# A change to a kernel

A Trainium2 kernel in raw Bass. Each change is traced through the code before it is run; then its result is given, and at the end why.

## The inputs

From the reference program:

~~~python
kernel_name = 'mk_seq_preln_d1_jaxref_r8_8e9254'
~~~

The reference program's inputs, by name, type and shape:

~~~text
L0_attn_hidden_states: float32 [16, 256, 256]
L0_attn_Wq: float32 [256, 256]
L0_attn_Wk: float32 [256, 256]
L0_attn_Wv: float32 [256, 256]
L0_attn_Wo: float32 [256, 256]
L0_attn_gamma: float32 [16]
L0_attn_beta: float32 [16]
L0_ffn_gate_w: float32 [64, 256]
L0_ffn_gate_up_proj: float32 [64, 256, 192]
L0_ffn_down_proj: float32 [64, 96, 256]
L0_ffn_shared_gate_w: float32 [192, 256]
L0_ffn_shared_up_w: float32 [192, 256]
L0_ffn_shared_down_w: float32 [256, 192]
~~~

## The kernel

This version passes the check below. Parts that the changes do not touch are left out, as marked.

~~~python
from contextlib import ExitStack
import numpy as np
import concourse.bass as bass
from concourse import mybir
F32, F16, BF16 = mybir.dt.float32, mybir.dt.float16, mybir.dt.bfloat16
I32, U32 = mybir.dt.int32, mybir.dt.uint32
ALU = mybir.AluOpType
ACT = mybir.ActivationFunctionType
AX = mybir.AxisListType.X
P = 128
NB, T, H = 16, 256, 256
NT = NB * T
HEADS, D = 16, 16
E, K, CAP = 64, 6, 64
I2 = 96
EPS = 1e-5
PAIRS = E // 2
ROW = H + E
ROWS = NT + P
U = 8
C_ID, C_BLK, C_TRI, C_ONE = 0, 128, 160, 288
C_DIAG, C_IOTA, C_P1, C_DUMP, C_HALF = 416, 432, 440, 441, 449
C_N = 453
def constants():
    c = np.zeros((P, C_N), np.float32)
    p = np.arange(P)
    c[:, C_ID:C_ID + P] = np.eye(P)
    for i in range(8):
        c[16 * i:16 * i + 16, C_BLK + i] = 1.0 / D
    c[:, C_TRI:C_TRI + P] = p[:, None] < p[None, :]
    c[:, C_ONE:C_ONE + P] = 1.0
    c[:, C_DIAG:C_DIAG + 16] = (p[:, None] // 8) == np.arange(16)
    c[:, C_IOTA:C_IOTA + 8] = np.arange(8)
    c[:, C_P1] = p + 1
    c[:, C_DUMP:C_DUMP + 8] = NT + 1 + (p[:, None] % 16) * 8 + np.arange(8)
    low = p < 64
    c[:, C_HALF] = low
    c[:, C_HALF + 1] = np.where(low, 0, NT + p)
    c[:, C_HALF + 2] = ~low
    c[:, C_HALF + 3] = np.where(low, NT + p, 0)
    return c
class Step:
    def __init__(self, n, parity):
        self.n, self.parity = n, parity
    def batch(self, offset):
        return self.n + offset, (self.parity + offset) % 2
def need(eng, sem, count):
    if isinstance(count, int) and count <= 0:
        return
    eng.wait_ge(sem, count)
def plain_wait(eng, ready, *counts):
    counts = [c for c in counts if not isinstance(c, int)]
    if counts:
        for c in counts:
            eng.to_reg(c)
        eng.wait_ge(ready, 1)
def block_kernel(nc, x, wq, wk, wv, wo, gamma, beta, wg, wgu, wdn, wsg, wsu, wsd, const, out):
    with ExitStack() as ctx:
        def sb(name, shape, dt=F32):
            return ctx.enter_context(nc.sbuf_tensor(name, shape, dt))
        sems = {}
        def sem(name):
            if name not in sems:
                sems[name] = ctx.enter_context(nc.semaphore(name))
            return sems[name]
        def dram(name, shape, dt=F32):
            return nc.dram_tensor(name, shape, dt, kind="Internal").ap()
        q_stack_d = [dram(f"q_stack_d{i}", (HEADS * 4 * D, T), F16) for i in range(2)]
        k_stack_d = [dram(f"k_stack_d{i}", (HEADS * 4 * D, T), F16) for i in range(2)]
        rows_d = dram("rows_d", (ROWS, ROW))
        acc_d = [dram(f"acc_d{i}", (ROWS, H)) for i in range(2)]
        table_d = dram("table_d", (E * CAP,))
        bank = [ctx.enter_context(nc.psum_tensor(f"bank{i}", [P, 512], F32)) for i in range(8)]
        S_BANK, O_BANK, G_BANK = bank[0:4], bank[4], bank[5:8]
        cst = sb("cst", [P, C_N])
        ident = cst[:, C_ID:C_ID + P]
# ... lines 77 to 79 left out
        x_all = sb("x_all", [P, 2 * NB, H])
# ... lines 81 to 116 left out
        a_sq = sb("a_sq", [P, 8, 384])
# ... lines 118 to 142 left out
        before = [sb(f"before{i}", [P, E], BF16) for i in range(2)]
        both = sb("both", [P, E], BF16)
# ... lines 145 to 156 left out
        tab_u = sb("tab_u", [P, 4, 8])
        tab_r = sb("tab_r", [PAIRS, P])
        slot_tok = sb("slot_tok", [P, PAIRS], U32)
        slot_a = sb("slot_a", [P, PAIRS], U32)
        slot_b = sb("slot_b", [P, PAIRS], U32)
        idx_g = sb("idx_g", [P, U], U32)
        idx_a = sb("idx_a", [P, U], U32)
        idx_b = sb("idx_b", [P, U], U32)
        zero = sb("zero", [P, ROW])
        w_gu = [sb(f"w_gu{i}", [P, 2, 2, 2 * I2]) for i in range(U)]
        w_dn = [sb(f"w_dn{i}", [I2, 2, H]) for i in range(U)]
        spare = a_sq[:].rearrange("p s m -> p (s m)")
        g_x = [spare[:, ROW * i:ROW * i + ROW] for i in range(4)]
        g_xt = [spare[:, 4 * ROW + H * i:4 * ROW + H * i + H].rearrange("p (c s) -> p c s", c=2) for i in range(2)]
        e_o = [spare[:, 4 * ROW + 2 * H + H * i:4 * ROW + 3 * H + H * i] for i in range(4)]
        e_th = [sb(f"e_th{i}", [P, I2]) for i in range(2)]
        e_t1 = [sb(f"e_t1{i}", [P, I2]) for i in range(2)]
        e_h = [sb(f"e_h{i}", [P, I2]) for i in range(2)]
        e_ht = [sb(f"e_ht{i}", [I2, P]) for i in range(2)]
        f_a = [x_all[:, 4 * i:4 * i + 4, :] for i in range(2)]
        f_b = [x_all[:, 8 + 4 * i:12 + 4 * i, :] for i in range(2)]
        x_d = x.rearrange("b (t p) h -> b p t h", p=P)
        out_d = out.rearrange("b (t p) h -> (b t) p h", p=P)
        rows_t = rows_d[0:NT, :].rearrange("(b t p) h -> b p t h", t=2, p=P)
        acc0_t = acc_d[0][0:NT, :].rearrange("(b t p) h -> b p t h", t=2, p=P)
        def pairs_of_blocks(ap):
            return ap.rearrange("p (s d) -> p s d", d=D)
        USES = ["xtr", "pos", "otr0", "otr1", "q", "k", "ontr", "var", "wo", "vtr", "v",
                "x2tr", "sg", "su", "gate", "so", "cmp0", "cmp1"]
        STAGE = {"xtr": 1, "q": 1, "k": 1, "var": 1, "vtr": 1, "v": 1, "otr0": -1, "otr1": -1, "ontr": -1,
                 "wo": -1, "x2tr": -2, "sg": -2, "su": -2, "gate": -2, "so": -2, "pos": -3, "cmp0": -3, "cmp1": -3}
        def g_bank(use):
            return G_BANK[USES.index(use) % 3]
        def active(s, offset):
            return not isinstance(s.n, int) or 0 <= s.n + offset < NB
        def bank_free(pe, s, use):
            i = USES.index(use)
            for back in range(1, 7):
                j = i - 3 * back
                prev, steps = USES[j % 18], (0 if j >= 0 else 1)
                b = s.n - steps + STAGE[prev]
                if isinstance(b, int) and not 0 <= b < NB:
                    continue
                pe.wait_ge(sem(prev + "_read"), b + 1)
                return
        block = ctx.enter_context(nc.Block())
        def pipeline(eng, body, first=-2):
            for n in range(first, 4):
                body(Step(n, n % 2))
            with eng.Fori(2, 6) as i:
                body(Step(2 * i, 0))
                body(Step(2 * i + 1, 1))
            for n in range(12, NB + 3):
                body(Step(n, n % 2))
        def load_expert(sp, pair, u):
            sp.dma_start(w_gu[u][:], wgu[bass.ds(2 * pair, 2)].rearrange("e (c p) m -> p e c m", p=P)).then_inc(sem(f"w_expert{u}"), 16)
            sp.dma_start(w_dn[u][:], wdn[bass.ds(2 * pair, 2)].rearrange("e p h -> p e h")).then_inc(sem(f"w_expert{u}"), 16)
        def load_sum(sp, j, u):
            for a, f in ((0, f_a), (1, f_b)):
                src = acc_d[a][0:NT, :].rearrange("(j t p) h -> j p t h", t=4, p=P)
                sp.dma_start(f[u], src[bass.ds(j, 1)].rearrange("o p t h -> p (o t) h")).then_inc(sem(f"sum_in{u}"), 16)
        def store_sum(sp, j, u):
            dst = out.rearrange("b (t p) h -> (b t) p h", p=P).rearrange("(j t) p h -> j p t h", t=4)
            sp.dma_start(dst[bass.ds(j, 1)].rearrange("o p t h -> p (o t) h"), f_a[u]).then_inc(sem("sum_out"), 16)
        @block.sync
        def _(sp):
            sp.dma_start(cst[:], const).then_inc(sem("const_in"), 16)
            sp.dma_start(gb[:, 0, :], gamma.rearrange("(o d) -> o d", o=1).to_broadcast([P, D])).then_inc(sem("w_in"), 16)
            sp.dma_start(gb[:, 1, :], beta.rearrange("(o d) -> o d", o=1).to_broadcast([P, D])).then_inc(sem("w_in"), 16)
# ... lines 226 to 228 left out
            for b in range(2):
                sp.dma_start(x_all[:, 2 * b:2 * b + 2, :], x_d[b]).then_inc(sem(f"x_in{b}"), 16)
            sp.dma_start(x_all[:, 4:6, :], x_d[2]).then_inc(sem("x_in"), 16)
            sp.dma_start(wo_s[:], wo.rearrange("(c p) m -> p c m", p=P)).then_inc(sem("w_in"), 16)
            for i, (w, m) in enumerate(((wsg, 192), (wsu, 192), (wg, 64))):
                sp.dma_start(s_raw[:, :, 192 * i:192 * i + m],
                             w.rearrange("(c p) m -> p c m", p=P)).then_inc(sem("w_in"), 16)
            sp.dma_start(wsd_s[:], wsd.rearrange("(m p) h -> p m h", p=I2)).then_inc(sem("w_in"), 16)
            sp.wait_ge(sem("zeroed"), 1)
            sp.dma_start(rows_d[NT:ROWS, :], zero[:]).then_inc(sem("zero_out"), 16)
            sp.dma_start(acc_d[0][NT:ROWS, :], zero[:, 0:H]).then_inc(sem("zero_out"), 16)
            for i in range(ROWS // P):
                sp.dma_start(acc_d[1][i * P:(i + 1) * P, :], zero[:, 0:H]).then_inc(sem("zero_out"), 16)
            for i in range(U):
                load_expert(sp, i, i)
            def body(s):
                if active(s, 3) and not (isinstance(s.n, int) and s.n < 0):
                    b, _p = s.batch(3)
                    sp.wait_ge(sem("x_in"), 16 * (s.n + 1))
                    sp.dma_start(x_all[:, bass.ds(2 * b, 2), :],
                                 x_d[bass.ds(b, 1)].rearrange("o p t h -> p (o t) h")).then_inc(sem("x_in"), 16)
                if active(s, -3):
                    b, p = s.batch(-3)
                    sp.wait_ge(sem("so_read"), b + 1)
                    sp.dma_start(acc0_t[bass.ds(b, 1)].rearrange("o p t h -> p (o t) h"), y[p][:]).then_inc(sem("y_out"), 16)
                    sp.wait_ge(sem("row"), b + 1)
                    sp.dma_start(rows_t[bass.ds(b, 1)].rearrange("o p t h -> p (o t) h"), row[p][:]).then_inc(sem("row_out"), 16)
                if active(s, 1):
                    b, p = s.batch(1)
                    plain_wait(sp, sem("ready"), 32 * (b - 1))
                    need(sp, sem("stack_in"), 32 * (b - 1))
                    for name, src, dst, order in (("q", q_hl, q_stack_d, (0, 0, 1, 1)), ("k", k_hl, k_stack_d, (0, 1, 0, 1))):
                        sp.wait_ge(sem(name + "_read"), b + 1)
                        for r, part in enumerate(order):
                            for c in range(2):
                                d4 = dst[p].rearrange("(h r d) t -> r h d t", h=HEADS, r=4)
                                sp.dma_start(d4[r, 8 * c:8 * c + 8], src[p][:, part, c, :]).then_inc(sem("stack_out"), 16)
                    sp.wait_ge(sem("stack_out"), 256 * (b + 1))
                    need(sp, sem("score7"), b - 1)
                    sp.dma_start(q_st[p][:], q_stack_d[p].rearrange("(g q) t -> q g t", q=P)).then_inc(sem("stack_in"), 16)
                    sp.dma_start(k_st[p][:], k_stack_d[p].rearrange("(g q) t -> q g t", q=P)).then_inc(sem("stack_in"), 16)
# ... lines 270 to 272 left out
            sp.wait_ge(sem("table_out"), 16)
            sp.dma_start(tab_r[:], table_d.rearrange("(g p) -> g p", p=P)).then_inc(sem("table_in"), 16)
            with sp.Fori(0, PAIRS // U - 1) as i:
                for u in range(U):
                    plain_wait(sp, sem("ready"), U * i + u + 1)
                    need(sp, sem("e_down"), U * i + u + 1)
                    load_expert(sp, U * i + U + u, u)
            sp.wait_ge(sem("added_a"), 16 * PAIRS)
            sp.wait_ge(sem("added_b"), 16 * PAIRS)
            load_sum(sp, 0, 0)
            load_sum(sp, 1, 1)
            with sp.Fori(0, 3) as i:
                for u in range(2):
                    sp.wait_ge(sem("summed"), 2 * i + u + 1)
                    store_sum(sp, 2 * i + u, u)
                    sp.wait_ge(sem("sum_out"), 16 * (2 * i + u + 1))
                    load_sum(sp, 2 * i + u + 2, u)
            for j in (6, 7):
                sp.wait_ge(sem("summed"), j + 1)
                store_sum(sp, j, j % 2)
            sp.wait_ge(sem("sum_out"), 128)
            sp.wait_ge(sem("zero_out"), 16 * (2 + ROWS // P))
        @block.tensor
        def _(pe):
            def split3(o, w, xx, first, last):
                pe.matmul(o, w[0], xx[0], start=first, stop=False)
                pe.matmul(o, w[1], xx[0], start=False, stop=False)
                return pe.matmul(o, w[0], xx[1], start=False, stop=last)
            def scores(s, g):
# ... lines 302 to 304 left out
                for h in range(4 * g, 4 * g + 4):
# ... lines 306 to 313 left out
                    if h % 2:
                        mm.then_inc(sem(f"score{h // 2}"), 1)
            def values(s, g):
                b, p = s.batch(0)
# ... lines 318 to 332 left out
            def transposes(s, use, src, after):
                bank_free(pe, s, use)
                pe.wait_ge(*after)
                o = g_bank(use)
                for c in range(2):
                    for t in range(2):
                        tr = pe.transpose(o[:, 256 * c + 128 * t:256 * c + 128 * t + 128], src[:, t, 128 * c:128 * c + 128], ident)
                tr.then_inc(sem(use), 1)
# ... lines 341 to 351 left out
            def body(s):
# ... lines 353 to 361 left out
                    pe.wait_ge(sem("before"), b + 1)
# ... lines 363 to 452 left out
                if active(s, -2):
# ... lines 454 to 456 left out
                    for t in range(2):
                        for m in range(2):
                            mm = pe.matmul(g_bank("so")[:, 256 * t:256 * t + 256], hs[:, m, 128 * t:128 * t + 128],
                                           wsd_s[:, m, :], start=m == 0, stop=m == 1)
                    mm.then_inc(sem("so"), 1)
                if active(s, -3):
                    b, p = s.batch(-3)
                    for half in range(2):
# ... lines 465 to 467 left out
                        for gr in range(2):
                            ex16 = slice(32 * half + 16 * gr, 32 * half + 16 * gr + 16)
                            for t in range(2):
                                mm = pe.matmul(g_bank(use)[:, 256 * gr:256 * gr + 256],
                                               hi_hot[:, t, ex16, :].rearrange("p e a -> p (e a)"),
                                               tok_hot[:, t, ex16, :, :].rearrange("p e w b -> p (e w b)"),
                                               start=t == 0, stop=t == 1)
                        mm.then_inc(sem(use), 1)
            pe.wait_ge(sem("const_in"), 16)
            pe.wait_ge(sem("w_ready"), 2)
            pe.wait_ge(sem("w_in"), 16 * 10)
            pipeline(pe, body)
            def gather_t(i, pair, u):
                pe.wait_ge(sem(f"gathered{u % 4}"), 16 * (2 * i + u // 4 + 1))
                need(pe, sem("g_xt"), pair - 1)
                o = bank[u % 2]
                for c in range(2):
                    tr = pe.transpose(o[:, 128 * c:128 * c + 128], g_x[u % 4][:, 128 * c:128 * c + 128], ident)
                tr.then_inc(sem("gtr"), 1)
            def gate_up(i, pair, u):
                pe.wait_ge(sem("g_xt"), pair + 1)
                pe.wait_ge(sem(f"w_expert{u}"), 32 * (i + 1))
                need(pe, sem("e_h"), pair - 1)
                o = bank[2 + u % 2]
                for c in range(2):
                    for e in range(2):
                        mm = pe.matmul(o[64 * e:64 * e + 64, 0:2 * I2], g_xt[u % 2][:, c, 64 * e:64 * e + 64], w_gu[u][:, e, c, :],
                                       start=c == 0, stop=c == 1, tile_position=(0, 64 * e), skip_group_check=True)
                mm.then_inc(sem("gu"), 1)
            def hidden_t(pair, u):
                pe.wait_ge(sem("e_h"), pair + 1)
                need(pe, sem("e_ht"), pair - 1)
                pe.transpose(bank[4 + u % 2][0:I2, 0:P], e_h[u % 2][:], ident).then_inc(sem("htr"), 1)
            def down(i, pair, u):
                pe.wait_ge(sem("e_ht"), pair + 1)
                pe.wait_ge(sem(f"w_expert{u}"), 32 * (i + 1))
                need(pe, sem("e_o"), pair - 1)
                o = bank[6 + u % 2]
                for e in range(2):
                    mm = pe.matmul(o[64 * e:64 * e + 64, 0:H], e_ht[u % 2][:, 64 * e:64 * e + 64], w_dn[u][:, e, :],
                                   start=True, stop=True, tile_position=(0, 64 * e), skip_group_check=True)
                mm.then_inc(sem("e_down"), 1)
            def experts(i):
                for u in range(U):
                    pair = U * i + u
                    gather_t(i, pair, u)
                    gate_up(i, pair, u)
                    hidden_t(pair, u)
                    down(i, pair, u)
            pe.wait_ge(sem("o_read1"), NB)
            pe.wait_ge(sem("cmp0_read"), NB)
            pe.wait_ge(sem("cmp1_read"), NB)
            pe.wait_ge(sem("pos_read"), NB)
            pe.wait_ge(sem("table_in"), 16)
            pe.transpose(bank[0][:, 0:PAIRS], tab_r[:], ident[0:PAIRS, 0:PAIRS]).then_inc(sem("table_t"), 1)
            pe.wait_ge(sem("slots"), 3)
            experts(0)
            with pe.Fori(1, PAIRS // U) as i:
                experts(i)
        @block.scalar
        def _(act):
            def squares(s, pair):
                b, p = s.batch(0)
                act.wait_ge(sem(f"score{pair}"), b + 1)
                need(act, sem(f"value{(pair // 2 - 2) % 4}"), b + 1 if pair >= 4 else b)
                for h in (2 * pair, 2 * pair + 1):
                    sq = act.activation(a_sq[:, h % 8, :], S_BANK[h % 4][:, 0:384], ACT.Square)
                sq.then_inc(sem(f"square{pair}"), 1)
            def out_copy(s, half):
                b, p = s.batch(0)
                act.wait_ge(sem(f"value{2 * half + 1}"), b + 1)
                if half == 0:
                    need(act, sem("otr1"), b)
                act.copy(o_t[:, 2 * half:2 * half + 2, :].rearrange("p g t -> p (g t)"), O_BANK[:]).then_inc(sem(f"o_read{half}"), 1)
            def flat(ap):
                return ap.rearrange("p c t -> p (c t)")
            def body(s):
# ... lines 545 to 581 left out
                if active(s, -2):
                    b, p = s.batch(-2)
                    act.wait_ge(sem("x2tr"), b + 1)
                    need(act, sem("gate"), b)
                    act.copy(flat(x2_hi[:]), g_bank("x2tr")[:]).then_inc(sem("x2_hi"), 1)
                    act.wait_ge(sem("sg"), b + 1)
                    need(act, sem("sg_read"), b)
                    act.activation(th[:], g_bank("sg")[0:I2, :], ACT.Tanh, scale=0.5).then_inc(sem("th"), 1)
                    act.wait_ge(sem("gneg"), b + 1)
                    need(act, sem("chosen"), b)
# ... lines 592 to 596 left out
                if active(s, 0):
                    out_copy(s, 1)
            act.wait_ge(sem("ready"), 1)
            pipeline(act, body)
            def experts(i):
                for u in range(U):
                    pair = U * i + u
                    act.wait_ge(sem("gtr"), pair + 1)
                    need(act, sem("gu"), pair - 1)
                    act.copy(g_xt[u % 2].rearrange("p c s -> p (c s)"), bank[u % 2][:, 0:256]).then_inc(sem("g_xt"), 1)
                    act.wait_ge(sem("gu"), pair + 1)
                    need(act, sem("e_t1"), pair - 1)
                    act.activation(e_th[u % 2][:], bank[2 + u % 2][:, 0:I2], ACT.Tanh, scale=0.5).then_inc(sem("e_th"), 1)
                    act.wait_ge(sem("htr"), pair + 1)
                    need(act, sem("e_down"), pair - 1)
                    act.copy(e_ht[u % 2][:], bank[4 + u % 2][0:I2, 0:P]).then_inc(sem("e_ht"), 1)
            experts(0)
            with act.Fori(1, PAIRS // U) as i:
                experts(i)
        @block.gpsimd
        def _(pool):
            pool.memset(zero[:], 0.0).then_inc(sem("zeroed"), 1)
            def masks(s, pair):
                b, p = s.batch(0)
                plain_wait(pool, sem("ready"), b + 1)
                need(pool, sem(f"square{pair}"), b + 1)
                h = 2 * pair % 8
                a = a_sq[:, h:h + 2, 0:2 * P]
                m = pool.affine_select(out=a, in_=a, pattern=[[0, 2], [0, 2], [1, P]], compare_op=ALU.is_ge, fill=0.0,
                                       base=0, channel_multiplier=-1)
                if pair % 2:
                    m.then_inc(sem(f"masked{pair // 2}"), 1)
            def body(s):
                if active(s, 2):
                    b, p = s.batch(2)
                    pool.wait_ge(sem("ve1"), b + 1)
                    need(pool, sem("xn"), b)
                    pool.tensor_tensor(rs1[:], ve1[:], mhalf[:], ALU.pow).then_inc(sem("rs1"), 1)
                if active(s, 0):
                    for pair in range(6):
                        masks(s, pair)
                if active(s, -1):
                    b, p = s.batch(-1)
                    pool.wait_ge(sem("ve2"), b + 1)
                    need(pool, sem("x2n"), b)
                    pool.tensor_tensor(rs2[:], ve2[:], mhalf[:], ALU.pow).then_inc(sem("rs2"), 1)
                if active(s, 0):
                    for pair in range(6, 8):
                        masks(s, pair)
            pool.wait_ge(sem("ready"), 1)
            pipeline(pool, body)
            pool.wait_ge(sem("slots"), 3)
            pool.wait_ge(sem("row_out"), 16 * NB)
            pool.wait_ge(sem("y_out"), 16 * NB)
            pool.wait_ge(sem("zero_out"), 16 * (2 + ROWS // P))
            def gather(pair, u, col):
                plain_wait(pool, sem("ready"), pair - 3)
                need(pool, sem("e_h"), pair - 3)
                need(pool, sem("gtr"), pair - 3)
                pool.indirect_dma_start(out=g_x[u % 4], out_offset=None, in_=rows_d[:, :],
                                        in_offset=bass.IndirectOffsetOnAxis(ap=col, axis=0)).then_inc(sem(f"gathered{u % 4}"), 16)
            def scatter(pair, u):
                plain_wait(pool, sem("ready"), pair + 1, 16 * pair)
                pool.wait_ge(sem("e_o"), pair + 1)
                for name, idx, dst in (("added_a", idx_a, acc_d[0]), ("added_b", idx_b, acc_d[1])):
                    plain_wait(pool, sem("ready"), 16 * pair)
                    need(pool, sem(name), 16 * pair)
                    pool.indirect_dma_start(out=dst[:, :], out_offset=bass.IndirectOffsetOnAxis(ap=idx[:, u:u + 1], axis=0),
                                            in_=e_o[u % 4], in_offset=None, compute_op=ALU.add).then_inc(sem(name), 16)
            def experts(i):
                if not isinstance(i, int):
                    pool.wait_ge(sem("added_a"), 16 * U * i)
                    pool.wait_ge(sem("added_b"), 16 * U * i)
                for j, (dst, src) in enumerate(((idx_g, slot_tok), (idx_a, slot_a), (idx_b, slot_b))):
                    pool.tensor_copy(dst[:], src[:, bass.ds(U * i, U)]).then_inc(sem("idx"), 1)
                pool.wait_ge(sem("idx"), 3 * i + 3)
                for u in range(3):
                    gather(U * i + u, u, idx_g[:, u:u + 1])
                for u in range(U):
                    if u + 3 < U:
                        gather(U * i + u + 3, u + 3, idx_g[:, u + 3:u + 4])
                    scatter(U * i + u, u)
            experts(0)
            with pool.Fori(1, PAIRS // U) as i:
                experts(i)
        @block.vector
        def _(dve):
            done = [0]
            def chain(ins):
                done[0] += 1
                ins.then_inc(sem("setup"), 1)
                dve.wait_ge(sem("setup"), done[0])
# ... lines 689 to 701 left out
            chain(dve.memset(b_mean[:], 0.0))
            dve.memset(b_c[:], 0.0).then_inc(sem("ready"), 1)
            dve.wait_ge(sem("ready"), 1)
            def ln1(b, p, x_pair):
# ... lines 706 to 708 left out
                plain_wait(dve, sem("ready"), b + 1)
# ... lines 710 to 716 left out
            def ln1_apply(b, p, x_pair):
                dve.wait_ge(sem("rs1"), b + 1)
                need(dve, sem("xtr"), b - 1)
                for t in range(2):
                    n = dve.tensor_scalar(xn[p][:, t, :], x_pair[:, t, :], mv1[:, t, 0:1], rs1[:, t:t + 1], ALU.subtract, ALU.mult)
                n.then_inc(sem("xn"), 1)
            def flat(ap):
                return ap.rearrange("p c t -> p (c t)")
# ... lines 725 to 731 left out
                dve.tensor_tensor(both[:], chosen[p][:, 0, :], chosen[p][:, 1, :], ALU.add).then_inc(sem("both"), 1)
                dve.wait_ge(sem("both"), b + 1)
                dve.tensor_tensor(before[1 - p][:], before[p][:], both[:], ALU.add).then_inc(sem("before"), 1)
# ... lines 735 to 755 left out
            def low_part(b, use, hi_sem, hi, lo, after_sem):
                dve.wait_ge(sem(hi_sem), b + 1)
                dve.tensor_tensor(lo, g_bank(use)[:], hi, ALU.subtract).then_inc(sem(after_sem), 1)
# ... lines 759 to 765 left out
                        plain_wait(dve, sem("ready"), 16 * (b - 1))
# ... lines 767 to 808 left out
                    plain_wait(dve, sem("ready"), b + 1)
# ... lines 810 to 813 left out
                    plain_wait(dve, sem("ready"), b + 1)
# ... lines 815 to 877 left out
                    plain_wait(dve, sem("ready"), b + 1)
# ... lines 879 to 886 left out
                    need(dve, sem("y_out"), 16 * (b - 1))
# ... lines 888 to 912 left out
            for hi, lo, raw in ((w_hi, w_lo, w_raw), (s_hi, s_lo, s_raw)):
                fl = lambda a: a[:].rearrange("p c m -> p (c m)")
                chain(dve.tensor_copy(fl(hi), fl(raw)))
                dve.tensor_tensor(fl(lo), fl(raw), fl(hi), ALU.subtract).then_inc(sem("w_ready"), 1)
            dve.wait_ge(sem("w_ready"), 2)
            dve.memset(both[:], 0.0).then_inc(sem("before"), 1)
# ... lines 919 to 927 left out
            chain(dve.tensor_tensor(tab_t[:], tab_t[:], tab_e[:], ALU.add))
            dve.tensor_scalar(tab_u[:], tab_t[:], -1.0, None, ALU.add).then_inc(sem("tab_u"), 1)
            dve.wait_ge(sem("table_t"), 1)
            dve.tensor_copy(slot_tok[:], bank[0][:, 0:PAIRS]).then_inc(sem("slots"), 1)
            for i, dst in enumerate((slot_a, slot_b)):
                dve.tensor_scalar(dst[:], bank[0][:, 0:PAIRS], cst[:, C_HALF + 2 * i:C_HALF + 2 * i + 1],
                                  cst[:, C_HALF + 2 * i + 1:C_HALF + 2 * i + 2], ALU.mult, ALU.add).then_inc(sem("slots"), 1)
            def experts(i):
                for u in range(U):
                    pair = U * i + u
                    dve.wait_ge(sem("e_th"), pair + 1)
                    gu = bank[2 + u % 2]
                    dve.scalar_tensor_tensor(e_t1[u % 2][:], e_th[u % 2][:], 1.0, gu[:, 0:I2], ALU.add, ALU.mult).then_inc(sem("e_t1"), 1)
                    dve.wait_ge(sem("e_t1"), pair + 1)
                    need(dve, sem("htr"), pair - 1)
                    dve.wait_ge(sem(f"gathered{u % 4}"), 16 * (2 * i + u // 4 + 1))
                    for e in range(2):
                        q = slice(64 * e, 64 * e + 64)
                        w = g_x[u % 4][q, bass.ds(H + 2 * U * i + 2 * u + e, 1)]
                        eh = dve.scalar_tensor_tensor(e_h[u % 2][q, :], e_t1[u % 2][q, :], w, gu[q, I2:2 * I2], ALU.mult, ALU.mult)
                    eh.then_inc(sem("e_h"), 1)
                    dve.wait_ge(sem("e_down"), pair + 1)
                    need(dve, sem("added_a"), 16 * (pair - 3))
                    need(dve, sem("added_b"), 16 * (pair - 3))
                    dve.tensor_copy(e_o[u % 4], bank[6 + u % 2][:, 0:H]).then_inc(sem("e_o"), 1)
            experts(0)
            with dve.Fori(1, PAIRS // U) as i:
                experts(i)
            def add(j, jj, u):
                dve.wait_ge(sem(f"sum_in{u}"), 32 * (jj + 1))
                fl = lambda a: a.rearrange("p t h -> p (t h)")
                dve.tensor_tensor(fl(f_a[u]), fl(f_a[u]), fl(f_b[u]), ALU.add).then_inc(sem("summed"), 1)
            with dve.Fori(0, 4) as i:
                for u in range(2):
                    add(2 * i + u, i, u)
IN_NAMES = ("x", "wq", "wk", "wv", "wo", "gamma", "beta", "wg", "wgu", "wdn", "wsg", "wsu", "wsd", "const")
def kernel(L0_attn_hidden_states, L0_attn_Wq, L0_attn_Wk, L0_attn_Wv, L0_attn_Wo, L0_attn_gamma, L0_attn_beta,
           L0_ffn_gate_w, L0_ffn_gate_up_proj, L0_ffn_down_proj, L0_ffn_shared_gate_w, L0_ffn_shared_up_w,
           L0_ffn_shared_down_w):
    import numpy as _np
    import concourse.bacc as _bacc
    from concourse import mybir as _mybir
    from concourse.bass_utils import run_bass_kernel_spmd as _run
    laid = (L0_attn_hidden_states, L0_attn_Wq.T, L0_attn_Wk.T, L0_attn_Wv.T, L0_attn_Wo.T, L0_attn_gamma, L0_attn_beta,
            L0_ffn_gate_w.T, L0_ffn_gate_up_proj, L0_ffn_down_proj, L0_ffn_shared_gate_w.T, L0_ffn_shared_up_w.T,
            L0_ffn_shared_down_w.T, constants())
    nc = _bacc.Bacc("TRN2", target_bir_lowering=False, num_devices=1)
    arrays, args = {}, []
    for name, a in zip(IN_NAMES, laid):
        a = _np.ascontiguousarray(a)
        arrays[f"in_{name}"] = a
        args.append(nc.dram_tensor(f"in_{name}", a.shape, _mybir.dt.from_np(a.dtype), kind="ExternalInput").ap())
    out = nc.dram_tensor("out_x", (NB, T, H), _mybir.dt.from_np(_np.dtype("float32")), kind="ExternalOutput").ap()
    block_kernel(nc, *args, out)
    got = _run(nc, [arrays], core_ids=[0])
    return got.results[0]["out_x"]
~~~

## The check

Each version is built for the chip and then run in the instruction-level simulator with its race detector on. The run must end, and the outputs must be finite and agree with the reference within bounds. A version can fail by a data race, a semaphore race, a deadlock, NaN or inf, wrong values, a read of memory that it has not written, or a refusal by the build. The simulator fills memory that was never written with NaN and refuses most reads of bytes that still belong to an earlier tile.

## Change 1, to the kernel above

~~~diff
--- before.py
+++ after.py
@@ -20,7 +20,7 @@
 U = 8
 C_ID, C_BLK, C_TRI, C_ONE = 0, 128, 160, 288
 C_DIAG, C_IOTA, C_P1, C_DUMP, C_HALF = 416, 432, 440, 441, 449
-C_N = 453
+C_N = 451
 def constants():
     c = np.zeros((P, C_N), np.float32)
     p = np.arange(P)
@@ -35,9 +35,7 @@
     c[:, C_DUMP:C_DUMP + 8] = NT + 1 + (p[:, None] % 16) * 8 + np.arange(8)
     low = p < 64
     c[:, C_HALF] = low
-    c[:, C_HALF + 1] = np.where(low, 0, NT + p)
-    c[:, C_HALF + 2] = ~low
-    c[:, C_HALF + 3] = np.where(low, NT + p, 0)
+    c[:, C_HALF + 1] = ~low
     return c
 class Step:
     def __init__(self, n, parity):
@@ -68,7 +66,6 @@
         q_stack_d = [dram(f"q_stack_d{i}", (HEADS * 4 * D, T), F16) for i in range(2)]
         k_stack_d = [dram(f"k_stack_d{i}", (HEADS * 4 * D, T), F16) for i in range(2)]
         rows_d = dram("rows_d", (ROWS, ROW))
-        acc_d = [dram(f"acc_d{i}", (ROWS, H)) for i in range(2)]
         table_d = dram("table_d", (E * CAP,))
         bank = [ctx.enter_context(nc.psum_tensor(f"bank{i}", [P, 512], F32)) for i in range(8)]
         S_BANK, O_BANK, G_BANK = bank[0:4], bank[4], bank[5:8]
@@ -157,28 +154,28 @@
         tab_u = sb("tab_u", [P, 4, 8])
         tab_r = sb("tab_r", [PAIRS, P])
         slot_tok = sb("slot_tok", [P, PAIRS], U32)
-        slot_a = sb("slot_a", [P, PAIRS], U32)
-        slot_b = sb("slot_b", [P, PAIRS], U32)
+        slot_f = sb("slot_f", [P, PAIRS])
         idx_g = sb("idx_g", [P, U], U32)
-        idx_a = sb("idx_a", [P, U], U32)
-        idx_b = sb("idx_b", [P, U], U32)
+        idx_s = sb("idx_s", [P, U], U32)
+        twice = sb("twice", [P, U])
+        picked = [sb(f"picked{i}", [PAIRS, P]) for i in range(2)]
         zero = sb("zero", [P, ROW])
         w_gu = [sb(f"w_gu{i}", [P, 2, 2, 2 * I2]) for i in range(U)]
         w_dn = [sb(f"w_dn{i}", [I2, 2, H]) for i in range(U)]
-        spare = a_sq[:].rearrange("p s m -> p (s m)")
-        g_x = [spare[:, ROW * i:ROW * i + ROW] for i in range(4)]
-        g_xt = [spare[:, 4 * ROW + H * i:4 * ROW + H * i + H].rearrange("p (c s) -> p c s", c=2) for i in range(2)]
-        e_o = [spare[:, 4 * ROW + 2 * H + H * i:4 * ROW + 3 * H + H * i] for i in range(4)]
+        spare = x_all[:].rearrange("p s m -> p (s m)")
+        g_x = [spare[:, ROW * i:ROW * i + ROW] for i in range(U)]
+        e_0 = U * ROW
+        g_xt = [spare[:, e_0 + H * i:e_0 + H * i + H].rearrange("p (c s) -> p c s", c=2) for i in range(2)]
+        e_o = [spare[:, e_0 + 2 * H + H * i:e_0 + 3 * H + H * i] for i in range(4)]
+        same = [spare[:, e_0 + 6 * H + H * i:e_0 + 7 * H + H * i].rearrange("p (e s) -> p e s", e=2) for i in range(4)]
         e_th = [sb(f"e_th{i}", [P, I2]) for i in range(2)]
         e_t1 = [sb(f"e_t1{i}", [P, I2]) for i in range(2)]
         e_h = [sb(f"e_h{i}", [P, I2]) for i in range(2)]
-        e_ht = [sb(f"e_ht{i}", [I2, P]) for i in range(2)]
-        f_a = [x_all[:, 4 * i:4 * i + 4, :] for i in range(2)]
-        f_b = [x_all[:, 8 + 4 * i:12 + 4 * i, :] for i in range(2)]
+        e_ht = [spare[0:I2, e_0 + 10 * H + H * i:e_0 + 11 * H + H * i].rearrange("p (e s) -> p e s", e=2) for i in range(2)]
         x_d = x.rearrange("b (t p) h -> b p t h", p=P)
-        out_d = out.rearrange("b (t p) h -> (b t) p h", p=P)
+        out_t = out.rearrange("b (t p) h -> b p t h", p=P)
+        out_rows = out.rearrange("b t h -> (b t) h")
         rows_t = rows_d[0:NT, :].rearrange("(b t p) h -> b p t h", t=2, p=P)
-        acc0_t = acc_d[0][0:NT, :].rearrange("(b t p) h -> b p t h", t=2, p=P)
         def pairs_of_blocks(ap):
             return ap.rearrange("p (s d) -> p s d", d=D)
         USES = ["xtr", "pos", "otr0", "otr1", "q", "k", "ontr", "var", "wo", "vtr", "v",
@@ -211,13 +208,19 @@
         def load_expert(sp, pair, u):
             sp.dma_start(w_gu[u][:], wgu[bass.ds(2 * pair, 2)].rearrange("e (c p) m -> p e c m", p=P)).then_inc(sem(f"w_expert{u}"), 16)
             sp.dma_start(w_dn[u][:], wdn[bass.ds(2 * pair, 2)].rearrange("e p h -> p e h")).then_inc(sem(f"w_expert{u}"), 16)
-        def load_sum(sp, j, u):
-            for a, f in ((0, f_a), (1, f_b)):
-                src = acc_d[a][0:NT, :].rearrange("(j t p) h -> j p t h", t=4, p=P)
-                sp.dma_start(f[u], src[bass.ds(j, 1)].rearrange("o p t h -> p (o t) h")).then_inc(sem(f"sum_in{u}"), 16)
-        def store_sum(sp, j, u):
-            dst = out.rearrange("b (t p) h -> (b t) p h", p=P).rearrange("(j t) p h -> j p t h", t=4)
-            sp.dma_start(dst[bass.ds(j, 1)].rearrange("o p t h -> p (o t) h"), f_a[u]).then_inc(sem("sum_out"), 16)
+        def behind(i, u, lag):
+            i, u = (i, u - lag) if u >= lag else (i - 1, u - lag + U)
+            if isinstance(i, int) and not 0 <= i < PAIRS // U:
+                return None
+            return U * i + u, u, i
+        def expert_steps(eng, step, lag):
+            for u in range(U):
+                step(0, u)
+            with eng.Fori(1, PAIRS // U) as i:
+                for u in range(U):
+                    step(i, u)
+            for u in range(lag):
+                step(PAIRS // U, u)
         @block.sync
         def _(sp):
             sp.dma_start(cst[:], const).then_inc(sem("const_in"), 16)
@@ -236,9 +239,6 @@
             sp.dma_start(wsd_s[:], wsd.rearrange("(m p) h -> p m h", p=I2)).then_inc(sem("w_in"), 16)
             sp.wait_ge(sem("zeroed"), 1)
             sp.dma_start(rows_d[NT:ROWS, :], zero[:]).then_inc(sem("zero_out"), 16)
-            sp.dma_start(acc_d[0][NT:ROWS, :], zero[:, 0:H]).then_inc(sem("zero_out"), 16)
-            for i in range(ROWS // P):
-                sp.dma_start(acc_d[1][i * P:(i + 1) * P, :], zero[:, 0:H]).then_inc(sem("zero_out"), 16)
             for i in range(U):
                 load_expert(sp, i, i)
             def body(s):
@@ -250,7 +250,7 @@
                 if active(s, -3):
                     b, p = s.batch(-3)
                     sp.wait_ge(sem("so_read"), b + 1)
-                    sp.dma_start(acc0_t[bass.ds(b, 1)].rearrange("o p t h -> p (o t) h"), y[p][:]).then_inc(sem("y_out"), 16)
+                    sp.dma_start(out_t[bass.ds(b, 1)].rearrange("o p t h -> p (o t) h"), y[p][:]).then_inc(sem("y_out"), 16)
                     sp.wait_ge(sem("row"), b + 1)
                     sp.dma_start(rows_t[bass.ds(b, 1)].rearrange("o p t h -> p (o t) h"), row[p][:]).then_inc(sem("row_out"), 16)
                 if active(s, 1):
@@ -277,21 +277,7 @@
                     plain_wait(sp, sem("ready"), U * i + u + 1)
                     need(sp, sem("e_down"), U * i + u + 1)
                     load_expert(sp, U * i + U + u, u)
-            sp.wait_ge(sem("added_a"), 16 * PAIRS)
-            sp.wait_ge(sem("added_b"), 16 * PAIRS)
-            load_sum(sp, 0, 0)
-            load_sum(sp, 1, 1)
-            with sp.Fori(0, 3) as i:
-                for u in range(2):
-                    sp.wait_ge(sem("summed"), 2 * i + u + 1)
-                    store_sum(sp, 2 * i + u, u)
-                    sp.wait_ge(sem("sum_out"), 16 * (2 * i + u + 1))
-                    load_sum(sp, 2 * i + u + 2, u)
-            for j in (6, 7):
-                sp.wait_ge(sem("summed"), j + 1)
-                store_sum(sp, j, j % 2)
-            sp.wait_ge(sem("sum_out"), 128)
-            sp.wait_ge(sem("zero_out"), 16 * (2 + ROWS // P))
+            sp.wait_ge(sem("added"), 16 * PAIRS)
         @block.tensor
         def _(pe):
             def split3(o, w, xx, first, last):
@@ -477,14 +463,19 @@
             pe.wait_ge(sem("w_ready"), 2)
             pe.wait_ge(sem("w_in"), 16 * 10)
             pipeline(pe, body)
-            def gather_t(i, pair, u):
+            def gather_t(pair, u, i):
                 pe.wait_ge(sem(f"gathered{u % 4}"), 16 * (2 * i + u // 4 + 1))
                 need(pe, sem("g_xt"), pair - 1)
                 o = bank[u % 2]
                 for c in range(2):
-                    tr = pe.transpose(o[:, 128 * c:128 * c + 128], g_x[u % 4][:, 128 * c:128 * c + 128], ident)
+                    tr = pe.transpose(o[:, 128 * c:128 * c + 128], g_x[u][:, 128 * c:128 * c + 128], ident)
                 tr.then_inc(sem("gtr"), 1)
-            def gate_up(i, pair, u):
+            def tokens(pair, u, i):
+                need(pe, sem("same"), pair - 1)
+                pe.wait_ge(sem("picked"), pair + 1)
+                pe.matmul(bank[u % 2][:, 256:384], cst[0:PAIRS, C_ONE:C_ONE + P], picked[u % 2][:],
+                          start=True, stop=True).then_inc(sem("tokens"), 1)
+            def gate_up(pair, u, i):
                 pe.wait_ge(sem("g_xt"), pair + 1)
                 pe.wait_ge(sem(f"w_expert{u}"), 32 * (i + 1))
                 need(pe, sem("e_h"), pair - 1)
@@ -494,36 +485,31 @@
                         mm = pe.matmul(o[64 * e:64 * e + 64, 0:2 * I2], g_xt[u % 2][:, c, 64 * e:64 * e + 64], w_gu[u][:, e, c, :],
                                        start=c == 0, stop=c == 1, tile_position=(0, 64 * e), skip_group_check=True)
                 mm.then_inc(sem("gu"), 1)
-            def hidden_t(pair, u):
+            def hidden_t(pair, u, i):
                 pe.wait_ge(sem("e_h"), pair + 1)
+                pe.wait_ge(sem("same"), pair + 1)
                 need(pe, sem("e_ht"), pair - 1)
-                pe.transpose(bank[4 + u % 2][0:I2, 0:P], e_h[u % 2][:], ident).then_inc(sem("htr"), 1)
-            def down(i, pair, u):
+                pe.matmul(bank[4 + u % 2][0:I2, 0:2 * P], e_h[u % 2][:], same[u % 4].rearrange("p e s -> p (e s)"),
+                          start=True, stop=True).then_inc(sem("htr"), 1)
+            def down(pair, u, i):
                 pe.wait_ge(sem("e_ht"), pair + 1)
-                pe.wait_ge(sem(f"w_expert{u}"), 32 * (i + 1))
                 need(pe, sem("e_o"), pair - 1)
-                o = bank[6 + u % 2]
                 for e in range(2):
-                    mm = pe.matmul(o[64 * e:64 * e + 64, 0:H], e_ht[u % 2][:, 64 * e:64 * e + 64], w_dn[u][:, e, :],
-                                   start=True, stop=True, tile_position=(0, 64 * e), skip_group_check=True)
+                    mm = pe.matmul(bank[6 + u % 2][:, 0:H], e_ht[u % 2][:, e, :], w_dn[u][:, e, :], start=e == 0, stop=e == 1)
                 mm.then_inc(sem("e_down"), 1)
-            def experts(i):
-                for u in range(U):
-                    pair = U * i + u
-                    gather_t(i, pair, u)
-                    gate_up(i, pair, u)
-                    hidden_t(pair, u)
-                    down(i, pair, u)
+            def expert_step(i, u):
+                for stage, lag in ((gather_t, 0), (tokens, 1), (gate_up, 1), (hidden_t, 2), (down, 3)):
+                    at = behind(i, u, lag)
+                    if at:
+                        stage(*at)
             pe.wait_ge(sem("o_read1"), NB)
             pe.wait_ge(sem("cmp0_read"), NB)
             pe.wait_ge(sem("cmp1_read"), NB)
             pe.wait_ge(sem("pos_read"), NB)
             pe.wait_ge(sem("table_in"), 16)
             pe.transpose(bank[0][:, 0:PAIRS], tab_r[:], ident[0:PAIRS, 0:PAIRS]).then_inc(sem("table_t"), 1)
-            pe.wait_ge(sem("slots"), 3)
-            experts(0)
-            with pe.Fori(1, PAIRS // U) as i:
-                experts(i)
+            pe.wait_ge(sem("slots"), 2)
+            expert_steps(pe, expert_step, 3)
         @block.scalar
         def _(act):
             def squares(s, pair):
@@ -598,21 +584,28 @@
                     out_copy(s, 1)
             act.wait_ge(sem("ready"), 1)
             pipeline(act, body)
-            def experts(i):
-                for u in range(U):
-                    pair = U * i + u
-                    act.wait_ge(sem("gtr"), pair + 1)
-                    need(act, sem("gu"), pair - 1)
-                    act.copy(g_xt[u % 2].rearrange("p c s -> p (c s)"), bank[u % 2][:, 0:256]).then_inc(sem("g_xt"), 1)
-                    act.wait_ge(sem("gu"), pair + 1)
-                    need(act, sem("e_t1"), pair - 1)
-                    act.activation(e_th[u % 2][:], bank[2 + u % 2][:, 0:I2], ACT.Tanh, scale=0.5).then_inc(sem("e_th"), 1)
-                    act.wait_ge(sem("htr"), pair + 1)
-                    need(act, sem("e_down"), pair - 1)
-                    act.copy(e_ht[u % 2][:], bank[4 + u % 2][0:I2, 0:P]).then_inc(sem("e_ht"), 1)
-            experts(0)
-            with act.Fori(1, PAIRS // U) as i:
-                experts(i)
+            def gathered_copy(pair, u, i):
+                act.wait_ge(sem("gtr"), pair + 1)
+                need(act, sem("gu"), pair - 1)
+                act.copy(g_xt[u % 2].rearrange("p c s -> p (c s)"), bank[u % 2][:, 0:256]).then_inc(sem("g_xt"), 1)
+            def gate_tanh(pair, u, i):
+                act.wait_ge(sem("gu"), pair + 1)
+                need(act, sem("e_t1"), pair - 1)
+                act.activation(e_th[u % 2][:], bank[2 + u % 2][:, 0:I2], ACT.Tanh, scale=0.5).then_inc(sem("e_th"), 1)
+            def hidden_copy(pair, u, i):
+                act.wait_ge(sem("htr"), pair + 1)
+                need(act, sem("e_down"), pair - 1)
+                act.copy(e_ht[u % 2].rearrange("p e s -> p (e s)"), bank[4 + u % 2][0:I2, 0:2 * P]).then_inc(sem("e_ht"), 1)
+            def output_copy(pair, u, i):
+                act.wait_ge(sem("e_down"), pair + 1)
+                need(act, sem("added"), 16 * (pair - 3))
+                act.copy(e_o[u % 4], bank[6 + u % 2][:, 0:H]).then_inc(sem("e_o"), 1)
+            def expert_step(i, u):
+                for stage, lag in ((output_copy, 3), (hidden_copy, 2), (gate_tanh, 1), (gathered_copy, 0)):
+                    at = behind(i, u, lag)
+                    if at:
+                        stage(*at)
+            expert_steps(act, expert_step, 3)
         @block.gpsimd
         def _(pool):
             pool.memset(zero[:], 0.0).then_inc(sem("zeroed"), 1)
@@ -645,40 +638,35 @@
                         masks(s, pair)
             pool.wait_ge(sem("ready"), 1)
             pipeline(pool, body)
-            pool.wait_ge(sem("slots"), 3)
+            pool.wait_ge(sem("slots"), 2)
             pool.wait_ge(sem("row_out"), 16 * NB)
             pool.wait_ge(sem("y_out"), 16 * NB)
-            pool.wait_ge(sem("zero_out"), 16 * (2 + ROWS // P))
-            def gather(pair, u, col):
-                plain_wait(pool, sem("ready"), pair - 3)
-                need(pool, sem("e_h"), pair - 3)
-                need(pool, sem("gtr"), pair - 3)
-                pool.indirect_dma_start(out=g_x[u % 4], out_offset=None, in_=rows_d[:, :],
-                                        in_offset=bass.IndirectOffsetOnAxis(ap=col, axis=0)).then_inc(sem(f"gathered{u % 4}"), 16)
-            def scatter(pair, u):
-                plain_wait(pool, sem("ready"), pair + 1, 16 * pair)
+            pool.wait_ge(sem("zero_out"), 16)
+            AHEAD = 6
+            def gather(pair, u, i):
+                need(pool, sem("e_h"), pair - U + 1)
+                need(pool, sem(f"gathered{u % 4}"), 16 * (2 * i + u // 4))
+                pool.tensor_copy(idx_g[:, u:u + 1], slot_tok[:, bass.ds(pair, 1)]).then_inc(sem("idx"), 1)
+                plain_wait(pool, sem("ready"), pair + 1)
+                pool.wait_ge(sem("idx"), pair + 1)
+                pool.indirect_dma_start(out=g_x[u], out_offset=None, in_=rows_d[:, :],
+                                        in_offset=bass.IndirectOffsetOnAxis(ap=idx_g[:, u:u + 1], axis=0)).then_inc(sem(f"gathered{u % 4}"), 16)
+            def scatter(pair, u, i):
+                plain_wait(pool, sem("ready"), pair + 1)
+                pool.wait_ge(sem("idx_s"), pair + 1)
                 pool.wait_ge(sem("e_o"), pair + 1)
-                for name, idx, dst in (("added_a", idx_a, acc_d[0]), ("added_b", idx_b, acc_d[1])):
-                    plain_wait(pool, sem("ready"), 16 * pair)
-                    need(pool, sem(name), 16 * pair)
-                    pool.indirect_dma_start(out=dst[:, :], out_offset=bass.IndirectOffsetOnAxis(ap=idx[:, u:u + 1], axis=0),
-                                            in_=e_o[u % 4], in_offset=None, compute_op=ALU.add).then_inc(sem(name), 16)
-            def experts(i):
-                if not isinstance(i, int):
-                    pool.wait_ge(sem("added_a"), 16 * U * i)
-                    pool.wait_ge(sem("added_b"), 16 * U * i)
-                for j, (dst, src) in enumerate(((idx_g, slot_tok), (idx_a, slot_a), (idx_b, slot_b))):
-                    pool.tensor_copy(dst[:], src[:, bass.ds(U * i, U)]).then_inc(sem("idx"), 1)
-                pool.wait_ge(sem("idx"), 3 * i + 3)
-                for u in range(3):
-                    gather(U * i + u, u, idx_g[:, u:u + 1])
-                for u in range(U):
-                    if u + 3 < U:
-                        gather(U * i + u + 3, u + 3, idx_g[:, u + 3:u + 4])
-                    scatter(U * i + u, u)
-            experts(0)
-            with pool.Fori(1, PAIRS // U) as i:
-                experts(i)
+                need(pool, sem("added"), 16 * pair)
+                pool.indirect_dma_start(out=out_rows, out_offset=bass.IndirectOffsetOnAxis(ap=idx_s[:, u:u + 1], axis=0),
+                                        in_=e_o[u % 4], in_offset=None, compute_op=ALU.add,
+                                        bounds_check=NT - 1, oob_is_err=False).then_inc(sem("added"), 16)
+            def expert_step(i, u):
+                at = behind(i, u, AHEAD)
+                if at:
+                    scatter(*at)
+                at = behind(i, u, 0)
+                if at:
+                    gather(*at)
+            expert_steps(pool, expert_step, AHEAD)
         @block.vector
         def _(dve):
             done = [0]
@@ -929,37 +917,43 @@
             dve.tensor_scalar(tab_u[:], tab_t[:], -1.0, None, ALU.add).then_inc(sem("tab_u"), 1)
             dve.wait_ge(sem("table_t"), 1)
             dve.tensor_copy(slot_tok[:], bank[0][:, 0:PAIRS]).then_inc(sem("slots"), 1)
-            for i, dst in enumerate((slot_a, slot_b)):
-                dve.tensor_scalar(dst[:], bank[0][:, 0:PAIRS], cst[:, C_HALF + 2 * i:C_HALF + 2 * i + 1],
-                                  cst[:, C_HALF + 2 * i + 1:C_HALF + 2 * i + 2], ALU.mult, ALU.add).then_inc(sem("slots"), 1)
-            def experts(i):
-                for u in range(U):
-                    pair = U * i + u
-                    dve.wait_ge(sem("e_th"), pair + 1)
-                    gu = bank[2 + u % 2]
-                    dve.scalar_tensor_tensor(e_t1[u % 2][:], e_th[u % 2][:], 1.0, gu[:, 0:I2], ALU.add, ALU.mult).then_inc(sem("e_t1"), 1)
-                    dve.wait_ge(sem("e_t1"), pair + 1)
-                    need(dve, sem("htr"), pair - 1)
-                    dve.wait_ge(sem(f"gathered{u % 4}"), 16 * (2 * i + u // 4 + 1))
-                    for e in range(2):
-                        q = slice(64 * e, 64 * e + 64)
-                        w = g_x[u % 4][q, bass.ds(H + 2 * U * i + 2 * u + e, 1)]
-                        eh = dve.scalar_tensor_tensor(e_h[u % 2][q, :], e_t1[u % 2][q, :], w, gu[q, I2:2 * I2], ALU.mult, ALU.mult)
-                    eh.then_inc(sem("e_h"), 1)
-                    dve.wait_ge(sem("e_down"), pair + 1)
-                    need(dve, sem("added_a"), 16 * (pair - 3))
-                    need(dve, sem("added_b"), 16 * (pair - 3))
-                    dve.tensor_copy(e_o[u % 4], bank[6 + u % 2][:, 0:H]).then_inc(sem("e_o"), 1)
-            experts(0)
-            with dve.Fori(1, PAIRS // U) as i:
-                experts(i)
-            def add(j, jj, u):
-                dve.wait_ge(sem(f"sum_in{u}"), 32 * (jj + 1))
-                fl = lambda a: a.rearrange("p t h -> p (t h)")
-                dve.tensor_tensor(fl(f_a[u]), fl(f_a[u]), fl(f_b[u]), ALU.add).then_inc(sem("summed"), 1)
-            with dve.Fori(0, 4) as i:
-                for u in range(2):
-                    add(2 * i + u, i, u)
+            dve.tensor_copy(slot_f[:], bank[0][:, 0:PAIRS]).then_inc(sem("slots"), 1)
+            dve.wait_ge(sem("slots"), 2)
+            def pick(pair, u, i):
+                need(dve, sem("tokens"), pair - 1)
+                dve.tensor_scalar(picked[u % 2][:], tab_r[:], ident[0:PAIRS, bass.ds(pair, 1)], None, ALU.mult).then_inc(sem("picked"), 1)
+            def equal_slots(pair, u, i):
+                dve.wait_ge(sem("tokens"), pair + 1)
+                need(dve, sem("htr"), pair - 3)
+                for e in range(2):
+                    half = cst[:, C_HALF + e:C_HALF + e + 1]
+                    eq = dve.tensor_scalar(same[u % 4][:, e, :], bank[u % 2][:, 256:384], slot_f[:, bass.ds(pair, 1)], half,
+                                           ALU.is_equal, ALU.mult)
+                eq.then_inc(sem("same"), 1)
+                dve.wait_ge(sem("same"), pair + 1)
+                dve.tensor_reduce(twice[:, u:u + 1], same[u % 4][:, 1, 0:64], AX, ALU.max).then_inc(sem("twice"), 1)
+                dve.wait_ge(sem("twice"), pair + 1)
+                need(dve, sem("added"), 16 * (pair - U + 1))
+                dve.scalar_tensor_tensor(idx_s[:, u:u + 1], twice[:, u:u + 1], float(2 * NT), slot_f[:, bass.ds(pair, 1)],
+                                         ALU.mult, ALU.add).then_inc(sem("idx_s"), 1)
+            def hidden(pair, u, i):
+                dve.wait_ge(sem("e_th"), pair + 1)
+                gu = bank[2 + u % 2]
+                dve.scalar_tensor_tensor(e_t1[u % 2][:], e_th[u % 2][:], 1.0, gu[:, 0:I2], ALU.add, ALU.mult).then_inc(sem("e_t1"), 1)
+                dve.wait_ge(sem("e_t1"), pair + 1)
+                need(dve, sem("htr"), pair - 1)
+                dve.wait_ge(sem(f"gathered{u % 4}"), 16 * (2 * i + u // 4 + 1))
+                for e in range(2):
+                    q = slice(64 * e, 64 * e + 64)
+                    w = g_x[u][q, bass.ds(H + 2 * pair + e, 1)]
+                    eh = dve.scalar_tensor_tensor(e_h[u % 2][q, :], e_t1[u % 2][q, :], w, gu[q, I2:2 * I2], ALU.mult, ALU.mult)
+                eh.then_inc(sem("e_h"), 1)
+            def expert_step(i, u):
+                for stage, lag in ((pick, 0), (hidden, 1), (equal_slots, 1)):
+                    at = behind(i, u, lag)
+                    if at:
+                        stage(*at)
+            expert_steps(dve, expert_step, 1)
 IN_NAMES = ("x", "wq", "wk", "wv", "wo", "gamma", "beta", "wg", "wgu", "wdn", "wsg", "wsu", "wsd", "const")
 def kernel(L0_attn_hidden_states, L0_attn_Wq, L0_attn_Wk, L0_attn_Wv, L0_attn_Wo, L0_attn_gamma, L0_attn_beta,
            L0_ffn_gate_w, L0_ffn_gate_up_proj, L0_ffn_down_proj, L0_ffn_shared_gate_w, L0_ffn_shared_up_w,
~~~

### Trace

1. Hunks in order.
 - `C_N` 453 to 451; the half columns become `low` (449) and `~low` (450).
 - `acc_d` is removed.
 - `slot_a`, `slot_b`, `idx_a`, `idx_b` are removed; `slot_f`, `idx_s`, `twice`, `picked` are added. `spare` moves from `a_sq` to `x_all`; `g_x` has 8 slots; `same` and `e_ht` are views; `out_t` and `out_rows` are new.
 - `load_sum`/`store_sum` are removed; `behind` and `expert_steps` are added.
 - SP zeroes only the rows tail, stores `y` into `out`, and ends on `added`.
 - PE: lags 0 to 3; new `tokens` in `bank[u % 2][:, 256:384]`; `hidden_t` and `down` combine two experts.
 - ACT: four lagged stages, now including the `e_o` copy.
 - Pool: gather 6 pairs ahead, one bounded accumulating scatter.
 - DVE: `pick`, `equal_slots`, `hidden`; the final add is removed.

2. Space. Removed bytes per partition: 256 + 64 + 1024 + 8 = 1352. Added: 128 + 32 + 32 + 1024 = 1216. SBUF does not grow. `x_all` has 32 × 256 = 8192 elements. `e_0` = 2560; `g_xt` ends at 3072, `e_o` at 4096, `same` at 5120, `e_ht` at 5632. All fit and are disjoint.

3. Is `x_all` still live when reused? Pool waits `y_out` and `row_out` at `16 * NB` before its first gather, after every batch's `y` exists. ACT writes `g_xt` only after `gtr`, behind `gathered`. DVE writes `same` only after `tokens`, which PE issues after `gather_t(0)`. The printed waits order these uses; the residual lines of `body` are left out.

4. `behind` by hand. i=0, u=2, lag 3 gives i=-1 and None. Symbolic i=1, u=0, lag 3 gives pair 5. Tail i=4, u=2, lag 3 gives pair 31, while lag 2 gives i=4 and None. Pool lag 6 covers pairs 26 to 31 in the tail. Every stage runs 32 times.

5. Duplicate indices in one scatter. `same[s', e, s]` is token equality times the half of s'. `hidden_t` therefore gives, for each slot s, the hidden row of its token in expert e; `down` sums both experts with `start=e == 0, stop=e == 1`. A token in both halves has the full sum in two slots. `twice` is the max over columns 0:64 of `same[.., 1, ..]`, nonzero only for a high-half duplicate, whose index grows by 8192 and exceeds `NT - 1`. Empty slots hold distinct indices from NT up and are also dropped. The arithmetic is right, and 12415 is exact in fp32.

6. Token row: `ones.T @ picked` with only row `pair` nonzero gives that row on 128 partitions. `tab_r` is ready through `table_t`, `slot_f` through `slots` 2. Column C_ONE is intact. The operands are legal: fp32 SBUF inputs, PSUM output, K=32 at partition 0. The 32 rows gathered by empty slots come from the zeroed tail, with `zero_out` 16 waited for.

7. DRAM: `y` is stored to `out` and Pool waits for all 256 counts. Each scatter waits `added` at `16 * pair`, so accumulates never overlap, as the Trainium skill's DMA rules demand. SP ends on 512. The removed waits on `added_a`, `added_b`, `sum_out` covered buffers that no longer exist.

8. Slot reuse. Gather of pair 8 needs `e_h` ≥ 1, so pair 0 has been used; `e_h` follows `gtr` transitively. `gathered0` for pair 4 waits 16 first, so one DMA at a time fills that semaphore, and a wait for 16n is met by one set of increments. `idx_g` slot 0 is rewritten for pair 8 after `gathered0` ≥ 32. `e_o` slot 0 for pair 4 waits `added` ≥ 16. `same` slot 0 for pair 4 waits `htr` ≥ 1. `idx_s` for pair 8 waits `added` ≥ 16. `twice` column 0 for pair 8: DVE has passed `gathered0` for pair 8, issued after `scatter(2)`, itself behind `idx_s` ≥ 3. Ordered.

9. Deadlock, at step k=10. PE runs `gather_t(10)`, `tokens(9)`, `gate_up(9)`, `hidden_t(8)`, `down(7)`. `gate_up(9)` wants `g_xt` 10, from ACT step 9. `hidden_t(8)` wants `e_h` and `same` 9, from DVE step 9. `down(7)` wants `e_ht` 8, from ACT step 9. ACT step 9 wants `e_down` 7, from PE step 9, which needs only ACT step 8 and DVE step 8. Pool `scatter(4)` wants `e_o` 5, from ACT step 7. No cycle. Tail: DVE finishes pair 31 at its only extra step; nothing later is awaited.

10. Weights: SP reloads after `e_down`; `down` lost its wait, but `gate_up` of the same pair had `w_expert{u}` ≥ 32(i+1) earlier on PE. Covered.

11. PSUM banks 2 to 7. `gate_up(pair)` waits `e_h` ≥ pair-1; Tanh and DVE reads of a pair are serial through `e_th`. Bank 4/5 waits `e_ht`, bank 6/7 waits `e_o`. Covered.

12. Banks 0 and 1 now hold two things: transposes in 0:256 and tokens in 256:384. Question: does anything keep ACT's read of one apart from PE's write of the other? Take pair 0. PE emits `gather_t(0)`, `gtr`=1; ACT `gathered_copy(0)` reads `bank[0][:, 0:256]`. At PE step 1, `gather_t(1)` writes bank 1 with `need(pe, sem("g_xt"), 0)`, skipped. Then `tokens(0)` needs `same` -1, skipped, and `picked` ≥ 1, set by DVE alone. It writes `bank[0][:, 256:384]`. The wait `g_xt` ≥ 1 comes only in `gate_up(0)`, afterwards. Nothing orders `tokens(0)` against ACT's copy from bank 0.

13. Middle trip: `tokens(9)` writes bank 1 after waits `picked` 10 and `same` 8, with `g_xt` known only to 9 (pair 8). ACT's copy of pair 9 may be reading bank 1. Same hole each pair.

14. Second pairing: `gather_t(10)` writes `bank[0][:, 0:256]` after `g_xt` ≥ 9. DVE's `equal_slots(8)` reads `bank[0][:, 256:384]` until `same` 9. PE at that point has waited for `same` 8 at most (`hidden_t(7)`); `same` 9 is first awaited in `hidden_t(8)`, later. Unordered too.

15. Are the columns enough to separate them? No byte overlaps. The Trainium skill's PSUM page says two engines on one bank and quadrant at once collide even at disjoint columns, and that the guard must go by bank × quadrant. Both pairs of accesses span all four quadrants. `tokens` also has `start=True`, which clears written-bits over the whole bank, though completed transposes need no accumulation. DVE against ACT in the same pair is ordered: `hidden` waits `e_th`, behind `g_xt`.

16. Weighing. Values, slot reuse, index bounds and progress hold on the printed lines. The one fault is bank sharing in banks 0/1, present from pair 0 on. It fails if the detector works by bank; a detector comparing bytes only would let it through, since no bytes are shared. `tensor_reduce` argument order and bounded accumulate rest on the builder and are not counted. The forecast is a PSUM bank conflict between PE's `tokens` write and ACT's `gathered_copy` read, with considerable doubt over detector granularity.

Verdict before the run: it fails with a data race (chance of passing: 47 in 100).

### Result

The version failed with a data race.

~~~text
PsumBankConflict: PSUM bank conflict (core 0): PE WRITE(bank0) and the earlier Activation READ(bank0) both use PSUM bank 0, partitions 0-31, and nothing orders them: the earlier instruction is Activation instruction #465 and engine PE is only synchronized with Activation instructions through #464.
Prior Instruction I-4077 : ACT TensorCopy wait:S[gtr]>=1 out=[dt.float32@x_all_set+2560:[[8192, 128], [1, 256]]] in=[dt.float32@bank0_set:[[512, 128], [1, 256]]]  update:S[g_xt]++1
Current Instruction I-3025 :  PE Matmult wait:S[picked]>=1 out=[dt.float32@bank0_set+256:[[512, 128], [1, 128]]] in=[dt.float32@picked0_set:[[128, 32], [1, 128]], dt.float32@cst_set+288:[[451, 32], [1, 128]]] start_tensor_calc=True stop_tensor_calc=True tile_size=(32, 128) tile_position=(0, 0)  update:S[tokens]++1
~~~

## Trying a fix

Step 12 found this fault: I-3025 is `tokens(0)`, waiting only for `picked`, and Activation #465, I-4077, is `gathered_copy(0)` reading bank0; PE is synchronized only through #464. Steps 13 and 14 give the repeated slip and its reverse, `gather_t` against `equal_slots`, mended here too.

~~~diff
--- before.py
+++ after.py
@@ -465,4 +465,5 @@
             pipeline(pe, body)
             def gather_t(pair, u, i):
+                need(pe, sem("same"), pair - 1)
                 pe.wait_ge(sem(f"gathered{u % 4}"), 16 * (2 * i + u // 4 + 1))
                 need(pe, sem("g_xt"), pair - 1)
@@ -472,4 +473,5 @@
                 tr.then_inc(sem("gtr"), 1)
             def tokens(pair, u, i):
+                pe.wait_ge(sem("g_xt"), pair + 1)
                 need(pe, sem("same"), pair - 1)
                 pe.wait_ge(sem("picked"), pair + 1)
~~~

`tokens` now follows ACT's copy of its pair, and `gather_t` follows DVE's compare two pairs back, so banks 0 and 1 have one user at a time. At PE step k the waits need only PE work through step k-1, so no cycle forms. No buffer grows. The remaining risk is a fault hidden behind this one, in the bounded accumulate, the index arithmetic or left-out lines; a pass is more likely than not. Chance of passing: 76 in 100.

The patched version passed the check.

The run confirms that both waits together let every step finish with right values; it tested neither hunk alone, nor anything on a chip. The patch cures the fault. It gives up overlap of PE's bank 0 and 1 writes with ACT's copy and DVE's compare. The forecast's "need only PE work through step k-1" is false: `same` also rests on Pool's `gathered` and `added` and SP's `w_expert`. Those waits look back to work of earlier steps, so its "no cycle forms" still holds. The `same` wait in `tokens` is redundant, and was so before the patch: `hidden_t` one step earlier already waits for that count.

## Why change 1 failed

The deciding rule is the Trainium skill's: a PSUM guard goes by bank × quadrant, and disjoint columns still collide. In the earlier kernel banks 0 and 1 served only the gather transposes in this phase, guarded by `gtr` and `g_xt`. On a chip the same overlap would raise `PSUM_COLLISION` and can return wrong read data (not run); the skill measured TensorE writes against ScalarE reads in one bank and quadrant.

The trace in hindsight. The forecast was right. Step 12 decided it, and step 15 supplied the rule. Step 9 is false in "needs only ACT step 8 and DVE step 8": PE step 9 also runs `gather_t(9)`, which waits for Pool's `gathered1` ≥ 48, and `gate_up(8)`, which waits for SP's `w_expert0` ≥ 64. Pool step 9 needs `idx_s` 4 from DVE step 4 and `e_o` 4 from ACT step 6, and SP's load needs `e_down` 1 from PE step 3; these look back to earlier steps, so no cycle follows. The result settles step 16's doubt: between two engines in PSUM the checker goes by bank and quadrant, whether or not they share bytes. The "bank sharing in banks 0/1" of step 16 holds two missing orders, step 12's and step 14's `gather_t(10)` against `equal_slots(8)`. No run reported the second; in the patched version `gather_t(10)` first waits for `same` ≥ 9. Step 3 partly rested on left-out `body` lines, and step 5's distinct empty-slot indices on left-out table lines. Step 6's "The 32 rows" is false: the zeroed tail `rows_d[NT:ROWS, :]` has 128 rows, and no printed line fixes the number of empty slots at 32. Step 7's "covered buffers that no longer exist" is false in part: DVE's waits on `added_a` and `added_b` guarded `e_o`, which remains and is now guarded by ACT's wait on `added`, and `sum_out` also covered the stores to `out`, whose last writes SP now awaits through `added`.

To carry over. When a change puts a second value into spare columns of a PSUM bank already in use, check that each engine's access is ordered, directly or through other waits, after every other engine's earlier access to the same bank and quadrant, whichever columns that access uses.
